# A change to a kernel

A Trainium2 kernel in raw Bass. Each change is traced through the code before it is run; then its result is given, and at the end why.

## The inputs

From the reference program:

~~~python
kernel_name = 'mk_flamingo_gated_d1_seqx_r4_f274e8'
~~~

The reference program's inputs, by name, type and shape:

~~~text
x: float32 [4, 512, 256]
ctx_1024: float32 [4, 512, 256]
g_xattn: float32 [1]
g_ffn: float32 [1]
L0_xattn_igate_kernel: float32 [768, 4]
L0_xattn_igate_bias: float32 [4]
L0_xattn_fgate_kernel: float32 [768, 4]
L0_xattn_fgate_bias: float32 [4]
L0_xattn_outnorm_scale: float32 [256]
L0_ffn_gate_w: float32 [9, 256]
L0_ffn_dyn_gate_w: float32 [8, 128, 256]
L0_ffn_dyn_up_w: float32 [8, 128, 256]
L0_ffn_dyn_down_w: float32 [8, 256, 128]
L0_ffn_sh_gate_w: float32 [1, 512, 256]
L0_ffn_sh_up_w: float32 [1, 512, 256]
L0_ffn_sh_down_w: float32 [1, 256, 512]
~~~

## The kernel

This version passes the check below. Parts that the changes do not touch are left out, as marked.

~~~python
import concourse.bass as bass
from concourse import mybir
from contextlib import ExitStack
def gated_mlstm_moe_block(nc, A, out):
    fp32, f32r, bf16, i32 = (mybir.dt.float32, mybir.dt.float32r, mybir.dt.bfloat16, mybir.dt.int32)
    ALU = mybir.AluOpType
    ACT = mybir.ActivationFunctionType
    AX = mybir.AxisListType
    P = 128
    B, SEQ, HD = 4, 512, 256
    NH, DH = 4, 64
    DA = DH + 1
    NC = SEQ // P
    NT = B * NC
    T = B * SEQ
    KH = HD // P
    E, EI = 8, 128
    SI = 512
    IC = SI // P
    CAP = 320
    EJ = 3
    EROWS = [128, 128, 64]
# ... lines 23 to 28 stand in the diff
    with ctx:
        def sb(name, shape, dt=fp32):
            return ctx.enter_context(nc.sbuf_tensor(name, shape, dt))
        def sem(name):
            return ctx.enter_context(nc.semaphore(name))
        def bank(name):
            return ctx.enter_context(nc.psum_tensor(name, [P, 512], fp32))
        def order(h):
            return (h % 2) * 2 + h // 2
        def bc(ap, axis, n):
            ap = ap.unsqueeze(axis)
            shape = list(ap.shape)
            shape[axis] = n
            return ap.to_broadcast(shape)
        xs = sb("xs", [P, NT, HD])
        v_aug = sb("v_aug", [P, NT, NH, DA])
        kT = sb("kT", [P, KH, T])
        qT = sb("qT", [P, KH, T])
        x2T = sb("x2T", [P, KH, T])
        normed = sb("normed", [P, 2, NC, HD])
        wgu_sh = sb("wgu_sh", [P, 2, KH, SI])
        wd_sh = sb("wd_sh", [P, IC, HD])
        wgu_dyn = sb("wgu_dyn", [P, 2, E, KH, EI])
# ... lines 52 to 58 stand in the diff
        out_scale = sb("out_scale", [P, HD])
        ident = sb("ident", [P, P])
# ... lines 61 to 64 left out
        iota1 = sb("iota1", [P, P], bf16)
# ... lines 66 to 76 left out
        m_half = sb("m_half", [P, 16])
# ... lines 78 to 86 stand in the diff
        dr = sb("dr", [P, NC, NH, P], f32r)
        u_t = sb("u_t", [P, NC, B, NH])
        w_t = sb("w_t", [P, NC, B, NH])
        n_t = sb("n_t", [P, NC, B, NH])
# ... lines 91 to 100 stand in the diff
        st_s = sb("st_s", [P, 16])
# ... lines 102 to 104 left out
        mean = sb("mean", [P, 16])
        var_eps = sb("var_eps", [P, 16])
        rstd = sb("rstd", [P, 16])
        den = sb("den", [P, 16])
# ... lines 109 to 114 stand in the diff
        lsh = sb("lsh", [P, NC, E])
# ... lines 116 to 123 left out
        before = sb("before", [P, NC, E])
# ... lines 125 to 135 left out
        t9 = sb("t9", [P, NC, E + 1])
        e9 = sb("e9", [P, NC, E + 1])
# ... lines 138 to 140 left out
        pk = sb("pk", [P, NC * E])
        onehot = sb("onehot", [P, NC * E, P], bf16)
        val = sb("val", [P, NT * E, NV], bf16)
# ... lines 144 to 146 left out
        slot_w = sb("slot_w", [P, E * EJ])
# ... lines 148 to 154 stand in the diff
        xg = k_flat[:, 0:n_xg].rearrange("p (r j h) -> p r j h", r=XR, j=EJ)
        xgT = k_flat[:, n_xg:n_xg + 2 * KH * CAP].rearrange("p (r k s) -> p r k s", r=2, k=KH)
        ys = q_flat[:, 0:n_ys].rearrange("p (r j h) -> p r j h", r=YR, j=EJ)
        act_d = q_flat[:, n_ys:n_ys + 2 * CAP].rearrange("p (r s) -> p r s", r=2)
# ... lines 159 to 177 stand in the diff
        small_in = sem("small_in")
        w_sh_in = sem("w_sh_in")
        w_dyn_in = sem("w_dyn_in")
        pool_step, dve_step, act_step = sem("pool_step"), sem("dve_step"), sem("act_step")
# ... lines 182 to 185 left out
        gate_w_ready = sem("gate_w_ready")
# ... lines 187 to 194 stand in the diff
        cols_psum, cols_ready = sem("cols_psum"), sem("cols_ready")
        d_psum, dexp_ready = sem("d_psum"), sem("dexp_ready")
        scores_psum = sem("scores_psum")
        c_ready, far_ready, near_psum = sem("c_ready"), sem("far_ready"), sem("near_psum")
# ... lines 199 to 212 stand in the diff
        slots_ready = sem("slots_ready")
# ... lines 214 to 220 left out
        @block.sync
# ... lines 222 to 235 stand in the diff
                    sp.dma_start(out_v[b - 1], xs[:, (b - 1) * NC:b * NC, :]).then_inc(o_stored[b - 1], 16)
            sp.wait_ge(o_ready, NC * B)
            sp.dma_start(out_v[B - 1], xs[:, (B - 1) * NC:B * NC, :]).then_inc(o_stored[B - 1], 16)
            for b in range(B):
                sp.wait_ge(x2_stored[b], 16)
                sp.wait_ge(o_stored[b], 16)
            sp.wait_ge(added, 16 * E * EJ)
        @block.gpsimd
        def _(pool):
            done = [0]
            def step(ins):
                done[0] += 1
                ins.then_inc(pool_step, 1)
                pool.wait_ge(pool_step, done[0])
# ... lines 250 to 265 left out
            pool.affine_select(out=tri_b[:, :], in_=tri_b[:, :], compare_op=ALU.is_ge, fill=0.0, base=0,
                               pattern=[[1, P]], channel_multiplier=-1)
            pool.affine_select(out=causal_b[:, :, :], in_=causal_b[:, :, :], compare_op=ALU.is_ge, fill=NEG, base=0,
                               pattern=[[0, NH], [1, P]], channel_multiplier=-1)
            pool.affine_select(out=tri_e[:, :, :], in_=tri_e[:, :, :], compare_op=ALU.is_gt, fill=0.0, base=0,
# ... lines 271 to 280 stand in the diff
                pool.tensor_tensor(rstd[:, 0:m], var_eps[:, 0:m], m_half[:, 0:m], ALU.pow).then_inc(signal, 1)
# ... lines 282 to 287 left out
            def add_x(b):
                pool.wait_ge(z_ready, b + 1)
                if b == 0:
                    pool.wait_ge(tanh_ready, 1)
                z = heads[:, b % 2, :, :, 0:DH]
# ... lines 293 to 312 stand in the diff
                    pool.wait_ge(xgT_psum, e - XR + 1)
                for j in range(EJ):
                    pool.indirect_dma_start(
                        out=xg[0:EROWS[j], e % XR, j, :], out_offset=None, in_=x2_dram[:, :],
                        in_offset=bass.IndirectOffsetOnAxis(ap=slot_g[0:EROWS[j], e * EJ + j:e * EJ + j + 1], axis=0),
                        bounds_check=T - 1, oob_is_err=False).then_inc(gathered[e % XR], 16)
# ... lines 319 to 340 left out
        def _(act):
            done = [0]
            def step(ins):
                done[0] += 1
# ... lines 345 to 360 stand in the diff
            act.activation(n_row[:, :], mld[:, :], ACT.Exp, scale=-1.0)
# ... lines 362 to 368 left out
            act.wait_ge(small_in, 16 * 5)
            act.activation(tanh_g[:, :], g_pair[:, :], ACT.Tanh).then_inc(tanh_ready, 1)
            def decay(n):
                act.wait_ge(d_psum, n + 1)
# ... lines 373 to 378 stand in the diff
                    act.copy(x2T[:, k, b * SEQ:(b + 1) * SEQ], t_ps[:, :]).then_inc(x2T_ready, 1)
            def copy_route(b):
                act.wait_ge(route_psum, b + 1)
                if b >= 2:
# ... lines 383 to 411 stand in the diff
                    act.wait_ge(du_psum, e - 1)
                act.copy(xgT[:, e % 2, 0, :], s0_ps[:, 0:CAP])
                act.copy(xgT[:, e % 2, 1, :], d_ps[:, 0:CAP]).then_inc(xgT_ready, 1)
# ... lines 415 to 423 left out
            for e in range(E + 1):
                if e < E:
# ... lines 426 to 429 left out
                    act.activation(sig[:, e % 2, 0:CAP], g_ps[:, 0:CAP], ACT.Tanh, scale=0.5).then_inc(dsig_ready, 1)
                if e >= 1:
                    weigh(e - 1)
# ... lines 433 to 439 stand in the diff
                        pe.wait_ge(qT_act if k == 0 else qT_dve, b)
                    for c in range(NC):
# ... lines 442 to 464 stand in the diff
                    pe.transpose(dst[:, c * P:(c + 1) * P], row[:, c * P:(c + 1) * P], ident[:, :])
            pe.wait_ge(decsel_ready, 1)
            pe.matmul(y_ps[:, 0:B * 2 * NC], par_sel[:, :], dec_sel[:, :, :, :].rearrange("p b a c -> p (b a c)"),
# ... lines 468 to 474 stand in the diff
                tok = slice(n * P, (n + 1) * P)
# ... lines 476 to 484 left out
                for h in range(NH):
                    g = slice(DH * (h % 2), DH * (h % 2) + DH)
                    i = h // 2
                    last = pe.matmul(qk_ps[h % 2][:, i * P:(i + 1) * P], kT[g, i, tok], qT[g, i, tok],
# ... lines 489 to 498 stand in the diff
                    pe.wait_ge(c_ready, n + 1)
                    pe.wait_ge(state_ready, n + 1)
# ... lines 501 to 505 left out
                if n + 1 < NT:
                    pe.wait_ge(uv_ready, n + 2)
                    for h in range(NH):
                        g = slice(DH * (h % 2), DH * (h % 2) + DH)
                        last = pe.matmul(kv_ps[g, h // 2, :], v_aug[:, n + 1, h, 0:DH], uv[:, (n + 1) % 2, h, :],
# ... lines 511 to 517 stand in the diff
                    if k >= 1:
                        pe.wait_ge(x2T_ready, KH * b + k)
                    for c in range(NC):
                        last = pe.transpose(t_ps[:, c * P:(c + 1) * P], normed[:, b % 2, c, k * P:(k + 1) * P],
                                            ident[:, :])
                    last.then_inc(x2T_psum, 1)
# ... lines 524 to 531 left out
            def count(b):
# ... lines 533 to 539 left out
# ... lines 540 to 545 stand in the diff
                        m = c * E + e
                        last = pe.matmul(slots_ps[:, e * EJ * NV:(e + 1) * EJ * NV], onehot[:, m, :],
                                         val_j[:, m, :, :].rearrange("p j v -> p (j v)"),
# ... lines 549 to 567 stand in the diff
                    last = pe.matmul(y_ps[:, 0:HD], act_sh[:, b % 2, i, c * P:(c + 1) * P], wd_sh[:, i, :],
                                     start=(i == 0), stop=(i == IC - 1))
                last.then_inc(y_psum, 1)
            for it in range(B + 3):
                for j in range(NC):
# ... lines 573 to 592 stand in the diff
# ... lines 593 to 627 left out
        def _(dve):
            done = [0]
            def step(ins):
                done[0] += 1
                ins.then_inc(dve_step, 1)
                dve.wait_ge(dve_step, done[0])
            def variance(m, width, eps, ready):
# ... lines 635 to 639 left out
# ... lines 640 to 645 stand in the diff
                    last = dve.bn_stats(st[:, c, :], xs[:, b * NC + c, :])
# ... lines 647 to 650 left out
                if b >= 2:
                    dve.wait_ge(qT_psum, KH * (b - 1))
                for c in range(NC):
# ... lines 654 to 663 stand in the diff
# ... lines 664 to 672 left out
# ... lines 673 to 698 stand in the diff
            dve.tensor_tensor(mld[:, :], cs[:, :], m_row[:, :], ALU.add)
            dve.tensor_scalar(negm[:, :], m_row[:, :], -1.0, None, ALU.mult).then_inc(mrow_ready, 1)
# ... lines 701 to 730 left out
            def decay_scores(n):
# ... lines 732 to 736 left out
                for a in range(2):
                    m = slice(a * 2 * P, (a + 1) * 2 * P)
                    last = dve.scalar_tensor_tensor(out=cmat[:, n % 2, m], in0=qk_ps[a], scalar=QSCALE,
# ... lines 740 to 748 stand in the diff
            def new_state(n):
                b, c = divmod(n, NC)
                dve.wait_ge(near_psum, n + 1)
# ... lines 752 to 764 stand in the diff
# ... lines 765 to 773 left out
            def head_stats(b):
# ... lines 775 to 788 left out
# ... lines 789 to 801 stand in the diff
                    last = dve.bn_stats(st[:, c, :], xs[:, b * NC + c, :])
                step(last)
                variance(NC, HD, 1e-5, None)
# ... lines 805 to 816 stand in the diff
# ... lines 817 to 819 left out
                dve.tensor_tensor(lsh[:, :, :], lg, bc(lmax[:, :], 2, E), ALU.subtract).then_inc(lsh_ready, 1)
# ... lines 821 to 862 left out
            def capacity(b):
                dve.wait_ge(csum_psum, b + 1)
                dve.tensor_copy(pos[:, :, :], csum_ps).then_inc(csum_read, 1)
                dve.wait_ge(csum_read, b + 1)
                step(dve.tensor_scalar(l9[:, :, 0:E], pos[:, :, :], float(CAP), None, ALU.is_le))
                step(dve.tensor_tensor(keep9[:, :, 0:E], l9[:, :, 0:E], valid[:, :, :], ALU.mult))
                step(dve.tensor_scalar(l9[:, :, :], keep9[:, :, :], -NEG, NEG, ALU.mult, ALU.add))
# ... lines 870 to 875 stand in the diff
                step(dve.scalar_tensor_tensor(out=tile_j[:, :], in0=pf, scalar=float(2 * P), in1=tile_j[:, :],
# ... lines 877 to 884 stand in the diff
                dve.tensor_reduce(rsum[:, :], e9[:, :, :], AX.X, ALU.add)
                step(dve.tensor_reduce(sdyn[:, :], e9[:, :, 0:E], AX.X, ALU.add))
                step(dve.reciprocal(rsum[:, :], rsum[:, :]))
                step(dve.tensor_scalar(rsum[:, :], rsum[:, :], half_gf[:, :], None, ALU.mult))
                dve.tensor_tensor(w_shared[:, b * NC:(b + 1) * NC], e9[:, :, E], rsum[:, :], ALU.mult)
                step(dve.tensor_tensor(sdyn[:, :], sdyn[:, :], rsum[:, :], ALU.mult))
                step(dve.tensor_tensor(rw[:, :, :], rw[:, :, :], bc(sdyn[:, :], 2, E), ALU.mult))
                step(dve.tensor_tensor(rw[:, :, :], rw[:, :, :], kf, ALU.mult))
                rf = rw[:, :, :].rearrange("p c e -> p (c e)")
                vb = val[:, b * NC * E:(b + 1) * NC * E, :]
                if b >= 1:
                    dve.wait_ge(slots_psum, b)
                step(dve.tensor_copy(vb[:, :, 2], rf))
                step(dve.tensor_tensor(res[:, :], rf, vb[:, :, 2], ALU.subtract))
                step(dve.tensor_copy(vb[:, :, 3], res[:, :]))
                step(dve.tensor_tensor(res[:, :], res[:, :], vb[:, :, 3], ALU.subtract))
# ... lines 901 to 924 stand in the diff
                dve.scalar_tensor_tensor(out=xs[:, n, :], in0=y_ps[:, 0:HD], scalar=w_shared[:, n:n + 1],
                                         in1=xs[:, n, :], op0=ALU.mult, op1=ALU.add).then_inc(o_ready, 1)
# ... lines 927 to 955 stand in the diff
# ... lines 956 to 972 left out
def kernel(**inputs):
# ... lines 974 to 976 left out
    a = {k: np.asarray(v) for k, v in inputs.items()}
# ... lines 978 to 1006 stand in the diff
~~~

## The check

Each version is built for the chip and then run in the instruction-level simulator with its race detector on. The run must end, and the outputs must be finite and agree with the reference within bounds. A version can fail by a data race, a semaphore race, a deadlock, NaN or inf, wrong values, a read of memory that it has not written, or a refusal by the build. The simulator fills memory that was never written with NaN and refuses most reads of bytes that still belong to an earlier tile.

## Change 1, to the kernel above

~~~diff
--- before.py
+++ after.py
@@ -23,6 +23,8 @@
     NV = 5
     XR, YR = 3, 2
     EMPTY = 4096.0
+    HS = SEQ // 2
+    NG = IC * 2
     QSCALE = float(DH) ** -0.5
     NEG = -1.0e30
     ctx = ExitStack()
@@ -52,7 +54,8 @@
         wd_dyn = sb("wd_dyn", [P, E, HD])
         w_route = sb("w_route", [P, KH, E + 1])
         w_gates = sb("w_gates", [P, 3 * KH, 2 * NH])
-        b_gates = sb("b_gates", [P, 2 * NH])
+        b_rows = sb("b_rows", [P, 2])
+        w_rows = sb("w_rows", [P, 2 * KH, 2, 8, NH])
         g_pair = sb("g_pair", [P, 2])
         tanh_g = sb("tanh_g", [P, 2])
         half_gf = sb("half_gf", [P, 1])
@@ -78,9 +81,9 @@
         act_sh = sb("act_sh", [P, 2, IC, SEQ])
         fmin, fabs, fexp, u_row, w_row, n_row, av, av_lo = (act_sh[:, i // IC, i % IC, :] for i in range(2 * IC))
         ones_row, av_hi = fexp, fabs.bitcast(f32r)
-        a_row = sb("a_row", [P, SEQ])
+        sig = sb("sig", [P, 2, SEQ])
+        a_row, negm = sig[:, 0, :], sig[:, 1, :]
         m_row = sb("m_row", [P, SEQ])
-        negm = sb("negm", [P, SEQ])
         dec_row = sb("dec_row", [P, NC])
         dec_sel = sb("dec_sel", [P, B, 2, NC])
         dl = sb("dl", [P, SEQ], f32r)
@@ -91,10 +94,10 @@
         dec_t = sb("dec_t", [P, B, 2, NC])
         dexp = sb("dexp", [P, 2, NH * P])
         cmat = sb("cmat", [P, 2, NH * P])
-        gate_tok = dexp[:, :, :].rearrange("p q (c r) -> p q c r", c=NC)
+        gi_row, gf_row = dexp[:, 0, :], dexp[:, 1, :]
         cs, mld = cmat[:, 0, :], cmat[:, 1, :]
         uv = sb("uv", [P, 2, NH, DA])
-        state = sb("state", [P, 2, 2, DA])
+        state = sb("state", [P, 2, 2, 2 * DA])
         far = sb("far", [P, 2, NH, DA])
         heads = sb("heads", [P, 2, NC, NH, DA])
         st = sb("st", [P, 16, 6])
@@ -109,6 +112,9 @@
         rden = sb("rden", [P, 16])
         rden2 = sb("rden2", [P, 16])
         hscale = sb("hscale", [P, 16])
+        hshift = sb("hshift", [P, 16])
+        scale2 = sb("scale2", [P, NC])
+        shift2 = sb("shift2", [P, NC])
         logit = sb("logit", [P, 2, NC, E + 1])
         lmax = sb("lmax", [P, NC])
         labs = sb("labs", [P, NC, E])
@@ -148,7 +154,6 @@
         slot_id = sb("slot_id", [P, E * EJ])
         slot_s = sb("slot_s", [P, E * EJ], i32)
         slot_g = sb("slot_g", [P, E * EJ], i32)
-        sig = sb("sig", [P, 2, SEQ])
         k_flat = kT[:, :, :].rearrange("p k t -> p (k t)")
         q_flat = qT[:, :, :].rearrange("p k t -> p (k t)")
         n_xg, n_ys = XR * EJ * HD, YR * EJ * HD
@@ -159,19 +164,21 @@
         s0_ps, s1_ps, d_ps, h_ps, t_ps, g_ps, u_ps, y_ps = (
             bank(s) for s in ("s0_ps", "s1_ps", "d_ps", "h_ps", "t_ps", "g_ps", "u_ps", "y_ps"))
         qk_ps = [s_[:, 0:2 * P] for s_ in (s0_ps, s1_ps)]
-        far_ps = [s_[:, 2 * P:2 * P + 2 * DA].rearrange("p (i d) -> p i d", i=2) for s_ in (s0_ps, s1_ps)]
+        far_ps = [s_[:, 2 * P:2 * P + 2 * DA] for s_ in (s0_ps, s1_ps)]
         kv_ps = h_ps[:, NH * DA:NH * DA + 2 * DA].rearrange("p (a d) -> p a d", a=2)
+        gate_ps = [g_ps, u_ps, y_ps, h_ps]
+        gu_ps = [g_ps, u_ps]
         near_ps = h_ps[:, 0:NH * DA].rearrange("p (h d) -> p h d", h=NH)
         route_ps = t_ps[:, 0:NC * (E + 1)].rearrange("p (c e) -> p c e", c=NC)
         csum_ps = t_ps[:, 64:64 + NC * E].rearrange("p (c e) -> p c e", c=NC)
         slots_ps = t_ps[:, 128:128 + E * EJ * NV]
         x2_dram = nc.dram_tensor("x2_rows", (T, HD), fp32, kind="Internal").ap()
-        x_v = A["x"].rearrange("(b c p) h -> b p c h", c=NC, p=P)
-        v_v = A["ctx"].rearrange("(n p) (h d) -> n p h d", p=P, h=NH)
+        x_v = A["x"].rearrange("p (b c) h -> b p c h", c=NC)
+        v_v = A["ctx"].rearrange("p (b c) (h d) -> b p (c h) d", c=NC, h=NH)
         kT_v = A["ctxT"].rearrange("(k p) (b s) -> b p k s", p=P, s=SEQ)
-        x2_v = x2_dram.rearrange("(b c p) h -> b p c h", c=NC, p=P)
-        out_v = out.rearrange("b (c p) h -> b p c h", p=P)
-        out_rows = out.rearrange("b s h -> (b s) h")
+        x2_v = x2_dram.rearrange("(p b c) h -> b p c h", c=NC, b=B)
+        out_v = out.rearrange("p (b c) h -> b p c h", c=NC)
+        out_rows = out.rearrange("p n h -> (p n) h")
         x_in = [sem(f"x_in{b}") for b in range(B)]
         k_in = sem("k_in")
         v_in = sem("v_in")
@@ -187,8 +194,8 @@
         var1_ready, rstd1_ready = sem("var1_ready"), sem("rstd1_ready")
         q_ready = sem("q_ready")
         qT_psum, qT_act, qT_dve = sem("qT_psum"), sem("qT_act"), sem("qT_dve")
-        gates_psum, gates_tok, gates_rows = sem("gates_psum"), sem("gates_tok"), sem("gates_rows")
-        fabs_ready, softplus_ready = sem("fabs_ready"), sem("softplus_ready")
+        gates_psum, gf_ready, gi_ready = sem("gates_psum"), sem("gf_ready"), sem("gi_ready")
+        softplus_ready = sem("softplus_ready")
         mrow_ready, exps_ready = sem("mrow_ready"), sem("exps_ready")
         drows_ready = sem("drows_ready")
         decsel_ready = sem("decsel_ready")
@@ -199,14 +206,16 @@
         uv_ready, state_ready, heads_ready = sem("uv_ready"), sem("state_ready"), sem("heads_ready")
         hvar_ready, hrstd_ready, z_ready, x1_ready = (
             sem("hvar_ready"), sem("hrstd_ready"), sem("z_ready"), sem("x1_ready"))
+        hscale_ready, scale2_ready = sem("hscale_ready"), sem("scale2_ready")
         var2_ready, rstd2_ready, x2_ready = sem("var2_ready"), sem("rstd2_ready"), sem("x2_ready")
         x2T_psum, x2T_ready = sem("x2T_psum"), sem("x2T_ready")
         route_psum, route_read = sem("route_psum"), sem("route_read")
         lsh_ready, ex_ready = sem("lsh_ready"), sem("ex_ready")
         valid_ready, csum_psum, csum_read = sem("valid_ready"), sem("csum_psum"), sem("csum_read")
         t9_ready, e9_ready = sem("t9_ready"), sem("e9_ready")
+        pk_ready, val_ready = sem("pk_ready"), sem("val_ready")
         onehot_ready, slots_psum, slots_read = sem("onehot_ready"), sem("slots_psum"), sem("slots_read")
-        g_psum, u_psum, sig_ready, act_ready = sem("g_psum"), sem("u_psum"), sem("sig_ready"), sem("act_ready")
+        gu_psum, sig_ready, act_ready = sem("gu_psum"), sem("sig_ready"), sem("act_ready")
         y_psum, o_ready = sem("y_psum"), sem("o_ready")
         x2_stored = [sem(f"x2_stored{b}") for b in range(B)]
         o_stored = [sem(f"o_stored{b}") for b in range(B)]
@@ -222,14 +231,16 @@
         def _(sp):
             for b in range(B):
                 sp.dma_start(xs[:, b * NC:(b + 1) * NC, :], x_v[b]).then_inc(x_in[b], 16)
-            for b in range(B):
                 sp.dma_start(kT[:, :, b * SEQ:(b + 1) * SEQ], kT_v[b]).then_inc(k_in, 16)
+            for b in range(B):
+                sp.dma_start(v_aug[:, b * NC:(b + 1) * NC, :, 0:DH].rearrange("p c h d -> p (c h) d"),
+                             v_v[b]).then_inc(v_in, 16)
             sp.dma_start(wgu_sh[:, :, :, :], A["wgu_sh"]).then_inc(w_sh_in, 16)
             sp.dma_start(wd_sh[:, :, :], A["wd_sh"]).then_inc(w_sh_in, 16)
             sp.dma_start(wgu_dyn[:, :, :, :, :], A["wgu_dyn"]).then_inc(w_dyn_in, 16)
             sp.dma_start(wd_dyn[:, :, :], A["wd_dyn"]).then_inc(w_dyn_in, 16)
             for b in range(B):
-                sp.wait_ge(x2_ready, NC * (b + 1))
+                sp.wait_ge(x2_ready, b + 1)
                 sp.dma_start(x2_v[b], normed[:, b % 2, :, :]).then_inc(x2_stored[b], 16)
                 if b >= 1:
                     sp.wait_ge(o_ready, NC * b)
@@ -271,10 +282,10 @@
                                pattern=[[1, E], [-1, E]], channel_multiplier=0)
             pool.iota(iota1[:, :], pattern=[[1, P]], base=1, channel_multiplier=0,
                       allow_small_or_imprecise_dtypes=True)
-            pool.iota(val[:, :, 0:1], pattern=[[0, NT * E], [0, 1]], base=0, channel_multiplier=1,
+            pool.iota(val[:, :, 0:1], pattern=[[0, NT * E], [0, 1]], base=-int(EMPTY), channel_multiplier=NT,
                       allow_small_or_imprecise_dtypes=True)
-            pool.iota(val[:, :, 1:2].rearrange("p (n e) v -> p n (e v)", e=E), pattern=[[P, NT], [0, E]],
-                      base=-int(EMPTY), channel_multiplier=0,
+            pool.iota(val[:, :, 1:2].rearrange("p (n e) v -> p n (e v)", e=E), pattern=[[1, NT], [0, E]],
+                      base=0, channel_multiplier=0,
                       allow_small_or_imprecise_dtypes=True).then_inc(consts_ready, 1)
             def rsqrt(m, ready, count, signal):
                 pool.wait_ge(ready, count)
@@ -293,20 +304,31 @@
                 xb = xs[:, b * NC:(b + 1) * NC, :].rearrange("p c (h d) -> p c h d", h=NH)
                 step(pool.tensor_tensor(z, z, bc(out_scale[:, :].rearrange("p (h d) -> p h d", h=NH), 1, NC), ALU.mult))
                 pool.tensor_tensor(xb, z, xb, ALU.add).then_inc(x1_ready, 1)
+            def one_hots(b):
+                pool.wait_ge(pk_ready, b + 1)
+                if b >= 1:
+                    pool.wait_ge(slots_psum, b)
+                for m in range(NC * E):
+                    last = pool.tensor_scalar(onehot[:, m, :], iota1[:, :], pk[:, m:m + 1], None, ALU.is_equal)
+                last.then_inc(onehot_ready, 1)
             for b in range(B):
                 rsqrt(NC, var1_ready, b + 1, rstd1_ready)
             pool.wait_ge(cols_ready, 1)
-            pool.wait_ge(v_in, 16 * NT)
+            pool.wait_ge(v_in, 16 * B)
             pool.wait_ge(ones_ready, 1)
-            for n in range(NT + NC):
+            for n in range(NT + 2 * NC):
                 if n < NT:
                     scaled_v(n)
-                if n >= NC and n % NC == 0:
+                if n >= 2 * NC and n % NC == 2:
+                    one_hots(n // NC - 2)
+                if NC <= n < NT + NC and n % NC == 0:
                     b = n // NC - 1
                     rsqrt(NC * NH, hvar_ready, b + 1, hrstd_ready)
-                if n >= NC and n % NC == 1:
+                if NC <= n < NT + NC and n % NC == 1:
                     b = n // NC - 1
                     add_x(b)
+                if NC <= n < NT + NC and n % NC == 2:
+                    b = n // NC - 1
                     rsqrt(NC, var2_ready, b + 1, rstd2_ready)
             def gather(e):
                 if e >= XR:
@@ -345,16 +367,18 @@
                 ins.then_inc(act_step, 1)
                 act.wait_ge(act_step, done[0])
             act.dma_start(w_gates[:, :, :], A["w_gates"]).then_inc(small_in, 16)
-            act.dma_start(b_gates[:, :], A["b_gates"].partition_broadcast(P)).then_inc(small_in, 16)
+            act.dma_start(b_rows[:, :], A["b_rows"]).then_inc(small_in, 16)
             act.dma_start(g_pair[:, :], A["g_pair"].partition_broadcast(P)).then_inc(small_in, 16)
             act.dma_start(out_scale[:, :], A["out_scale"].partition_broadcast(P)).then_inc(small_in, 16)
             act.dma_start(w_route[:, :, :], A["w_route"]).then_inc(small_in, 16)
-            for n in range(NT):
-                act.dma_start(v_aug[:, n, :, 0:DH], v_v[n]).then_inc(v_in, 16)
             for b in range(B):
                 act.wait_ge(qT_psum, 2 * b + 1)
                 act.copy(qT[:, 0, b * SEQ:(b + 1) * SEQ], s0_ps[:, :]).then_inc(qT_act, 1)
-            act.wait_ge(fabs_ready, 1)
+            for b in range(B):
+                act.wait_ge(gates_psum, b + 1)
+                act.copy(gf_row[32 * b:32 * b + 32, :], gate_ps[b][32:64, :]).then_inc(gf_ready, 1)
+            act.wait_ge(gf_ready, B)
+            step(act.activation(fabs[:, :], gf_row[:, :], ACT.Abs, bias=b_rows[:, 1:2]))
             step(act.activation(fexp[:, :], fabs[:, :], ACT.Exp, scale=-1.0))
             act.activation(fabs[:, :], fexp[:, :], ACT.Ln, bias=1.0).then_inc(softplus_ready, 1)
             act.wait_ge(mrow_ready, 1)
@@ -373,6 +397,22 @@
                 if n >= 2:
                     act.wait_ge(c_ready, n - 1)
                 act.activation(dexp[:, n % 2, :], d_ps[:, :], ACT.Exp).then_inc(dexp_ready, 1)
+            def norm_heads(b):
+                hb = heads[:, b % 2, :, :, :].rearrange("p c h d -> p (c h) d")
+                act.wait_ge(hscale_ready, b + 1)
+                for g in range(NC * NH):
+                    last = act.activation(hb[:, g, 0:DH], hb[:, g, 0:DH], ACT.Identity, scale=hscale[:, g:g + 1],
+                                          bias=hshift[:, g:g + 1])
+                last.then_inc(z_ready, 1)
+            def norm_rows(b):
+                act.wait_ge(scale2_ready, b + 1)
+                if b >= 2:
+                    act.wait_ge(x2_stored[b - 2], 16)
+                    act.wait_ge(x2T_psum, KH * (b - 1))
+                for c in range(NC):
+                    last = act.activation(normed[:, b % 2, c, :], xs[:, b * NC + c, :], ACT.Identity,
+                                          scale=scale2[:, c:c + 1], bias=shift2[:, c:c + 1])
+                last.then_inc(x2_ready, 1)
             def copy_x2T(b):
                 for k in range(KH):
                     act.wait_ge(x2T_psum, KH * b + k + 1)
@@ -383,29 +423,34 @@
                     act.wait_ge(t9_ready, b - 1)
                 act.copy(logit[:, b % 2, :, :], route_ps).then_inc(route_read, 1)
             def gate_sigmoid(b, i):
-                m = IC * b + i
-                act.wait_ge(g_psum, m + 1)
+                m = NG * b + i
+                act.wait_ge(gu_psum, m + 1)
                 if m >= 2:
                     act.wait_ge(act_ready, m - 1)
-                act.activation(sig[:, m % 2, :], g_ps[:, :], ACT.Tanh, scale=0.5).then_inc(sig_ready, 1)
+                act.activation(sig[:, m % 2, 0:HS], gu_ps[m % 2][:, 0:HS], ACT.Tanh, scale=0.5).then_inc(sig_ready, 1)
             for it in range(B + 3):
                 for j in range(NC):
                     n = NC * it + j
+                    b = it - 2
                     if it < B:
                         decay(n)
+                    if 2 <= it <= B + 1:
+                        gate_sigmoid(b, 2 * j)
+                    if 1 <= it <= B and j == 0:
+                        norm_heads(it - 1)
                     if 1 <= it <= B and j == 2:
+                        norm_rows(it - 1)
+                    if 1 <= it <= B and j == 3:
                         copy_x2T(it - 1)
-                    if 1 <= it <= B and j == 3:
                         copy_route(it - 1)
                     if 2 <= it <= B + 1:
-                        b = it - 2
+                        if j == 1:
+                            act.wait_ge(t9_ready, b + 1)
+                            act.activation(e9[:, :, :], t9[:, :, :], ACT.Exp).then_inc(e9_ready, 1)
+                        gate_sigmoid(b, 2 * j + 1)
                         if j == 0:
                             act.wait_ge(lsh_ready, b + 1)
                             act.activation(ex[:, :, :], lsh[:, :, :], ACT.Exp).then_inc(ex_ready, 1)
-                        if j == 2:
-                            act.wait_ge(t9_ready, b + 1)
-                            act.activation(e9[:, :, :], t9[:, :, :], ACT.Exp).then_inc(e9_ready, 1)
-                        gate_sigmoid(b, j)
             def copy_xgT(e):
                 act.wait_ge(xgT_psum, e + 1)
                 if e >= 2:
@@ -433,7 +478,14 @@
         @block.tensor
         def _(pe):
             pe.wait_ge(consts_ready, 1)
-            for b in range(B):
+            pe.wait_ge(gate_w_ready, 1)
+            pe.wait_ge(k_in, 16 * B)
+            def gates_k(b):
+                for m in range(KH):
+                    pe.matmul(gate_ps[b][0:64, :], w_rows[:, KH + m, :, :, :].rearrange("p q j h -> p (q j h)"),
+                              kT[:, m, b * SEQ:(b + 1) * SEQ], start=(m == 0), stop=False)
+            for b in range(B):
+                gates_k(b)
                 pe.wait_ge(q_ready, b + 1)
                 for k, dst in ((0, s0_ps), (1, d_ps)):
                     if b >= 1:
@@ -442,23 +494,13 @@
                         last = pe.transpose(dst[:, c * P:(c + 1) * P], normed[:, b % 2, c, k * P:(k + 1) * P],
                                             ident[:, :])
                     last.then_inc(qT_psum, 1)
-            pe.wait_ge(gate_w_ready, 1)
-            pe.wait_ge(k_in, 16 * B)
             for b in range(B):
                 pe.wait_ge(qT_act, b + 1)
                 pe.wait_ge(qT_dve, b + 1)
-                for n in range(b * NC, (b + 1) * NC):
-                    s = slice(n * P, (n + 1) * P)
-                    for m in range(2 * KH):
-                        src = qT if m < KH else kT
-                        last = pe.matmul(t_ps[:, n * 2 * NH:(n + 1) * 2 * NH], src[:, m % KH, s], w_gates[:, m, :],
-                                         start=(m == 0), stop=(m == 2 * KH - 1))
-            last.then_inc(gates_psum, 1)
-            pe.wait_ge(gates_tok, 1)
-            for q, dst in ((1, u_ps), (0, g_ps)):
-                for c in range(NC):
-                    last = pe.transpose(dst[:, c * P:(c + 1) * P], gate_tok[:, q, c, :], ident[:, :])
-                last.then_inc(gates_rows, 1)
+                for m in range(KH):
+                    last = pe.matmul(gate_ps[b][0:64, :], w_rows[:, m, :, :, :].rearrange("p q j h -> p (q j h)"),
+                                     qT[:, m, b * SEQ:(b + 1) * SEQ], start=False, stop=(m == KH - 1))
+                last.then_inc(gates_psum, 1)
             pe.wait_ge(exps_ready, 1)
             for row, dst, c0 in ((u_row, s0_ps, 0), (w_row, d_ps, 1), (n_row, h_ps, 0)):
                 for c in range(c0, NC):
@@ -468,7 +510,7 @@
                       start=True, stop=True).then_inc(cols_psum, 1)
             pe.wait_ge(drows_ready, 1)
             pe.wait_ge(cols_ready, 1)
-            pe.wait_ge(v_in, 16 * NT)
+            pe.wait_ge(v_in, 16 * B)
             pe.wait_ge(ones_ready, 1)
             def scores(n):
                 b, c = divmod(n, NC)
@@ -489,10 +531,8 @@
                                      start=True, stop=True)
                 if c > 0:
                     pe.wait_ge(state_ready, n)
-                    for h in range(NH):
-                        g = slice(DH * (h % 2), DH * (h % 2) + DH)
-                        last = pe.matmul(far_ps[h % 2][:, h // 2, :], qT[g, h // 2, tok],
-                                         state[g, (n - 1) % 2, h // 2, :], start=True, stop=True)
+                    for i in range(2):
+                        last = pe.matmul(far_ps[i], qT[:, i, tok], state[:, (n - 1) % 2, i, :], start=True, stop=True)
                 last.then_inc(scores_psum, 1)
             def near(n):
                 if n >= 0:
@@ -511,7 +551,7 @@
                                          start=True, stop=True)
                 last.then_inc(near_psum, 1)
             def transpose_x2(b):
-                pe.wait_ge(x2_ready, NC * (b + 1))
+                pe.wait_ge(x2_ready, b + 1)
                 if b >= 1:
                     pe.wait_ge(csum_read, b)
                 for k in range(KH):
@@ -540,6 +580,7 @@
                 pe.matmul(csum_ps, tri_b[:, :], valid_b[:, :, :], start=False, stop=True).then_inc(csum_psum, 1)
             def list_slots(b):
                 pe.wait_ge(onehot_ready, b + 1)
+                pe.wait_ge(val_ready, EJ * (b + 1))
                 pe.wait_ge(route_read, min(b + 2, B))
                 for e in range(E):
                     for c in range(NC):
@@ -549,19 +590,19 @@
                                          start=(c == 0), stop=(c == NC - 1))
                 last.then_inc(slots_psum, 1)
             def gate_up(b, i):
-                m = IC * b + i
-                s = slice(b * SEQ, (b + 1) * SEQ)
+                m = NG * b + i
+                s = slice(b * SEQ + (i % 2) * HS, b * SEQ + (i % 2 + 1) * HS)
                 if m == 0:
                     pe.wait_ge(w_sh_in, 32)
-                for w, dst, signal in ((0, g_ps, g_psum), (1, u_ps, u_psum)):
-                    if m >= 1:
-                        pe.wait_ge(act_ready, m)
+                if m >= 2:
+                    pe.wait_ge(act_ready, m - 1)
+                for w in range(2):
                     for k in range(KH):
-                        last = pe.matmul(dst[:, :], wgu_sh[:, w, k, i * P:(i + 1) * P], x2T[:, k, s],
-                                         start=(k == 0), stop=(k == KH - 1))
-                    last.then_inc(signal, 1)
+                        last = pe.matmul(gu_ps[m % 2][:, w * HS:(w + 1) * HS], wgu_sh[:, w, k, (i // 2) * P:(i // 2 + 1) * P],
+                                         x2T[:, k, s], start=(k == 0), stop=(k == KH - 1))
+                last.then_inc(gu_psum, 1)
             def down(b, c):
-                pe.wait_ge(act_ready, IC * (b + 1))
+                pe.wait_ge(act_ready, NG * (b + 1))
                 if b * NC + c >= 1:
                     pe.wait_ge(o_ready, b * NC + c)
                 for i in range(IC):
@@ -573,20 +614,22 @@
                     n = NC * it + j
                     if it < B:
                         scores(n)
+                    if 2 <= it <= B + 1:
+                        gate_up(it - 2, 2 * j)
                     if n <= NT:
                         near(n - 1)
+                    if 1 <= it <= B and j == 3:
+                        transpose_x2(it - 1)
                     if 2 <= it <= B + 1:
+                        gate_up(it - 2, 2 * j + 1)
                         if j == 1:
                             count(it - 2)
-                        gate_up(it - 2, j)
-                    if 1 <= it <= B and j == 2:
-                        transpose_x2(it - 1)
+                    if 3 <= it <= B + 2:
+                        down(it - 3, j)
                     if 1 <= it <= B and j == 3:
                         route(it - 1)
                     if 2 <= it <= B + 1 and j == 3:
                         list_slots(it - 2)
-                    if 3 <= it <= B + 2:
-                        down(it - 3, j)
             def spread(e):
                 pe.wait_ge(gathered[e % XR], 16 * EJ * (e // XR + 1))
                 if e >= 1:
@@ -640,6 +683,14 @@
                 step(dve.scalar_tensor_tensor(out=st_d2[:, 0:m], in0=st_d[:, 0:m], scalar=0.25, in1=st_d[:, 0:m],
                                               op0=ALU.mult, op1=ALU.mult))
             dve.memset(v_aug[:, :, :, DH:DA].rearrange("p n h d -> p (n h d)"), 1.0).then_inc(ones_ready, 1)
+            dve.memset(state[:, :, :, :].rearrange("p r i d -> p (r i d)"), 0.0)
+            dve.wait_ge(small_in, 16 * 5)
+            for m in range(KH):
+                for q in range(2):
+                    wq, wk, wv = (bc(w_gates[:, m + KH * i, q * NH:(q + 1) * NH], 1, 8) for i in range(3))
+                    dve.tensor_copy(w_rows[:, m, q, :, :], wq)
+                    last = dve.tensor_tensor(w_rows[:, KH + m, q, :, :], wk, wv, ALU.add)
+            last.then_inc(gate_w_ready, 1)
             for b in range(B):
                 dve.wait_ge(x_in[b], 16)
                 for c in range(NC):
@@ -654,10 +705,6 @@
                     last = dve.tensor_scalar(normed[:, b % 2, c, :], xs[:, b * NC + c, :], mean[:, c:c + 1],
                                              rstd[:, c:c + 1], ALU.subtract, ALU.mult)
                 last.then_inc(q_ready, 1)
-                if b == 0:
-                    dve.wait_ge(small_in, 16 * 5)
-                    dve.tensor_tensor(w_gates[:, KH:2 * KH, :], w_gates[:, KH:2 * KH, :], w_gates[:, 2 * KH:3 * KH, :],
-                                      ALU.add).then_inc(gate_w_ready, 1)
                 dve.wait_ge(qT_psum, KH * b + 2)
                 dve.tensor_copy(qT[:, 1, b * SEQ:(b + 1) * SEQ], d_ps[:, :]).then_inc(qT_dve, 1)
             dve.wait_ge(consts_ready, 1)
@@ -673,26 +720,17 @@
             step(dve.tensor_tensor(parity[:, :], head_of[:, 0:2], head_of[:, 2:4], ALU.add))
             for a in range(2):
                 dve.tensor_copy(par_sel[:, a * DH:(a + 1) * DH], parity[:, a:a + 1].to_broadcast([P, DH]))
-            dve.wait_ge(gates_psum, 1)
-            gp = t_ps[:, 0:NT * 2 * NH].rearrange("p (b c q h) -> p c q b h", c=NC, q=2, h=NH)
-            for c in range(NC):
-                for q in range(2):
-                    last = dve.tensor_tensor(
-                        gate_tok[:, q, c, :].rearrange("p (b j h) -> p b j h", j=8, h=NH),
-                        bc(gp[:, c, q, :, :], 2, 8),
-                        bc(bc(b_gates[:, q * NH:(q + 1) * NH], 1, 8), 1, B), ALU.add)
-            last.then_inc(gates_tok, 1)
-            dve.wait_ge(gates_rows, 1)
-            dve.tensor_scalar(fmin[:, :], u_ps[:, :], 0.0, None, ALU.min)
-            step(dve.tensor_copy(w_row[:, :], u_ps[:, :]))
-            dve.scalar_tensor_tensor(out=fabs[:, :], in0=w_row[:, :], scalar=-1.0, in1=w_row[:, :],
-                                     op0=ALU.mult, op1=ALU.max).then_inc(fabs_ready, 1)
+            for b in range(B):
+                dve.wait_ge(gf_ready, b + 1)
+                dve.tensor_copy(gi_row[32 * b:32 * b + 32, :], gate_ps[b][0:32, :]).then_inc(gi_ready, 1)
+            dve.wait_ge(gi_ready, B)
+            step(dve.tensor_scalar(fmin[:, :], gf_row[:, :], b_rows[:, 1:2], 0.0, ALU.add, ALU.min))
             dve.wait_ge(softplus_ready, 1)
             dve.memset(ones_row[:, :], 1.0)
             step(dve.tensor_tensor(fmin[:, :], fmin[:, :], fabs[:, :], ALU.subtract))
             step(dve.tensor_tensor_scan(cs[:, :], ones_row[:, :], fmin[:, :], 0.0, ALU.mult, ALU.add))
-            dve.wait_ge(gates_rows, 2)
-            step(dve.tensor_tensor(a_row[:, :], g_ps[:, :], cs[:, :], ALU.subtract))
+            step(dve.scalar_tensor_tensor(out=a_row[:, :], in0=gi_row[:, :], scalar=b_rows[:, 0:1], in1=cs[:, :],
+                                          op0=ALU.add, op1=ALU.subtract))
             step(dve.tensor_tensor_scan(m_row[:, :], ones_row[:, :], a_row[:, :], -3.0e38, ALU.mult, ALU.max))
             dve.tensor_tensor(dec_row[:, 1:NC], m_row[:, P - 1:(NC - 1) * P:P], m_row[:, 2 * P - 1:NC * P:P],
                               ALU.subtract)
@@ -740,9 +778,10 @@
                                                     in1=dexp[:, n % 2, m], op0=ALU.mult, op1=ALU.mult)
                 last.then_inc(c_ready, 1)
                 if c > 0:
-                    for a in range(2):
-                        last = dve.tensor_tensor(far[:, n % 2, a:NH:2, :], far_ps[a], bc(w_t[:, c, b, a:NH:2], 2, DA),
-                                                 ALU.mult)
+                    for i in range(2):
+                        last = dve.tensor_tensor(far[:, n % 2, 2 * i:2 * i + 2, :],
+                                                 far_ps[i].rearrange("p (h d) -> p h d", h=2),
+                                                 bc(w_t[:, c, b, 2 * i:2 * i + 2], 2, DA), ALU.mult)
                     last.then_inc(far_ready, 1)
                 else:
                     dve.memset(far[:, n % 2, :, :], 0.0).then_inc(far_ready, 1)
@@ -752,13 +791,18 @@
                 if n >= 2:
                     dve.wait_ge(scores_psum, n)
                 if c == 0 or c == NC - 1:
-                    dve.tensor_copy(state[:, n % 2, :, :], kv_ps).then_inc(state_ready, 1)
+                    for a in range(2):
+                        g, d = slice(DH * a, DH * a + DH), slice(DA * a, DA * a + DA)
+                        last = dve.tensor_copy(state[g, n % 2, :, d], kv_ps[g, :, :])
+                    last.then_inc(state_ready, 1)
                 else:
                     dve.wait_ge(state_ready, n)
-                    for a in range(2):
-                        last = dve.scalar_tensor_tensor(
-                            out=state[:, n % 2, a, :], in0=state[:, (n - 1) % 2, a, :], scalar=dec_t[:, b, a, c:c + 1],
-                            in1=kv_ps[:, a, :], op0=ALU.mult, op1=ALU.add)
+                    for i in range(2):
+                        for a in range(2):
+                            g, d = slice(DH * a, DH * a + DH), slice(DA * a, DA * a + DA)
+                            last = dve.scalar_tensor_tensor(
+                                out=state[g, n % 2, i, d], in0=state[g, (n - 1) % 2, i, d],
+                                scalar=dec_t[g, b, i, c:c + 1], in1=kv_ps[g, i, :], op0=ALU.mult, op1=ALU.add)
                     last.then_inc(state_ready, 1)
             def join(n):
                 b, c = divmod(n, NC)
@@ -789,13 +833,12 @@
                 step(dve.tensor_tensor(st_v[:, :], st_v[:, :], rden2[:, :], ALU.mult))
                 dve.tensor_scalar(var_eps[:, :], st_v[:, :], 1e-6, None, ALU.add).then_inc(hvar_ready, 1)
             def head_norm(b):
-                hb = heads[:, b % 2, :, :, :].rearrange("p c h d -> p (c h) d")
                 dve.wait_ge(hrstd_ready, b + 1)
+                if b >= 1:
+                    dve.wait_ge(z_ready, b)
                 step(dve.tensor_tensor(hscale[:, :], rstd[:, :], rden[:, :], ALU.mult))
-                for g in range(NC * NH):
-                    last = dve.tensor_scalar(hb[:, g, 0:DH], hb[:, g, 0:DH],
-                                             mean[:, g:g + 1], hscale[:, g:g + 1], ALU.subtract, ALU.mult)
-                last.then_inc(z_ready, 1)
+                dve.scalar_tensor_tensor(out=hshift[:, :], in0=mean[:, :], scalar=-1.0, in1=hscale[:, :],
+                                         op0=ALU.mult, op1=ALU.mult).then_inc(hscale_ready, 1)
             def norm2_stats(b):
                 dve.wait_ge(x1_ready, b + 1)
                 for c in range(NC):
@@ -805,12 +848,11 @@
                 dve.tensor_tensor(var_eps[:, 0:NC], st_v[:, 0:NC], st_d2[:, 0:NC], ALU.add).then_inc(var2_ready, 1)
             def norm2(b):
                 dve.wait_ge(rstd2_ready, b + 1)
-                if b >= 2:
-                    dve.wait_ge(x2_stored[b - 2], 16)
-                    dve.wait_ge(x2T_psum, KH * (b - 1))
-                for c in range(NC):
-                    dve.tensor_scalar(normed[:, b % 2, c, :], xs[:, b * NC + c, :], mean[:, c:c + 1],
-                                      rstd[:, c:c + 1], ALU.subtract, ALU.mult).then_inc(x2_ready, 1)
+                if b >= 1:
+                    dve.wait_ge(x2_ready, b)
+                dve.tensor_copy(scale2[:, :], rstd[:, 0:NC])
+                dve.scalar_tensor_tensor(out=shift2[:, :], in0=mean[:, 0:NC], scalar=-1.0, in1=rstd[:, 0:NC],
+                                         op0=ALU.mult, op1=ALU.mult).then_inc(scale2_ready, 1)
             def choose(b):
                 lg = logit[:, b % 2, :, 0:E]
                 pq = "p (c i) j -> p c i j"
@@ -870,6 +912,8 @@
                 step(dve.tensor_tensor(l9[:, :, :], l9[:, :, :], logit[:, b % 2, :, :], ALU.add))
                 step(dve.tensor_reduce(lmax[:, :], l9[:, :, :], AX.X, ALU.max))
                 dve.tensor_tensor(t9[:, :, :], l9[:, :, :], bc(lmax[:, :], 2, E + 1), ALU.subtract).then_inc(t9_ready, 1)
+                if b >= 1:
+                    dve.wait_ge(onehot_ready, b)
                 kf = keep9[:, :, 0:E]
                 pf = pos[:, :, :].rearrange("p c e -> p (c e)")
                 step(dve.tensor_scalar(tile_j[:, :], pf, float(P), None, ALU.is_gt))
@@ -877,8 +921,8 @@
                                               op0=ALU.is_gt, op1=ALU.add))
                 step(dve.scalar_tensor_tensor(out=pk[:, :], in0=tile_j[:, :], scalar=-float(P), in1=pf,
                                               op0=ALU.mult, op1=ALU.add))
-                step(dve.tensor_tensor(pk[:, :].rearrange("p (c e) -> p c e", c=NC),
-                                       pk[:, :].rearrange("p (c e) -> p c e", c=NC), kf, ALU.mult))
+                dve.tensor_tensor(pk[:, :].rearrange("p (c e) -> p c e", c=NC),
+                                  pk[:, :].rearrange("p (c e) -> p c e", c=NC), kf, ALU.mult).then_inc(pk_ready, 1)
             def weights(b):
                 kf = keep9[:, :, 0:E]
                 dve.wait_ge(e9_ready, b + 1)
@@ -901,24 +945,22 @@
                 step(dve.tensor_copy(vb[:, :, 4], res[:, :]))
                 for j in range(EJ):
                     dve.scalar_tensor_tensor(out=val_j[:, :, j, :], in0=bc(tile_j[:, :], 2, NV), scalar=float(j),
-                                             in1=vb, op0=ALU.is_equal, op1=ALU.mult)
-                for m in range(NC * E):
-                    last = dve.tensor_scalar(onehot[:, m, :], iota1[:, :], pk[:, m:m + 1], None, ALU.is_equal)
-                last.then_inc(onehot_ready, 1)
+                                             in1=vb, op0=ALU.is_equal,
+                                             op1=ALU.mult).then_inc(val_ready, 1)
             def add_slots(b):
                 dve.wait_ge(slots_psum, b + 1)
                 sf = slots[:, :, :, :].rearrange("p e j v -> p (e j v)")
                 dve.tensor_tensor(sf, sf, slots_ps, ALU.add).then_inc(slots_read, 1)
                 dve.wait_ge(slots_read, b + 1)
             def silu_mul(b, i):
-                m = IC * b + i
+                m = NG * b + i
                 dve.wait_ge(sig_ready, m + 1)
                 if b >= 2 and i == 0:
                     dve.wait_ge(y_psum, NC * (b - 1))
-                step(dve.scalar_tensor_tensor(out=sig[:, m % 2, :], in0=sig[:, m % 2, :], scalar=1.0, in1=g_ps[:, :],
-                                              op0=ALU.add, op1=ALU.mult))
-                dve.wait_ge(u_psum, m + 1)
-                dve.tensor_tensor(act_sh[:, b % 2, i, :], sig[:, m % 2, :], u_ps[:, :], ALU.mult).then_inc(act_ready, 1)
+                step(dve.scalar_tensor_tensor(out=sig[:, m % 2, 0:HS], in0=sig[:, m % 2, 0:HS], scalar=1.0,
+                                              in1=gu_ps[m % 2][:, 0:HS], op0=ALU.add, op1=ALU.mult))
+                dve.tensor_tensor(act_sh[:, b % 2, i // 2, (i % 2) * HS:(i % 2 + 1) * HS], sig[:, m % 2, 0:HS],
+                                  gu_ps[m % 2][:, HS:2 * HS], ALU.mult).then_inc(act_ready, 1)
             def shared_out(b, c):
                 n = b * NC + c
                 dve.wait_ge(y_psum, n + 1)
@@ -927,29 +969,31 @@
             for it in range(B + 3):
                 for j in range(NC):
                     n = NC * it + j
+                    b = it - 2
                     if it < B:
                         decay_scores(n)
                     if 1 <= n <= NT:
                         join(n - 1)
                     if it < B:
                         new_state(n)
+                    if 2 <= it <= B + 1:
+                        silu_mul(b, 2 * j)
                     if 1 <= it <= B:
                         if j == 0:
                             head_stats(it - 1)
                             head_norm(it - 1)
-                        if j == 1:
+                        if j == 2:
                             norm2_stats(it - 1)
                             norm2(it - 1)
                     if 2 <= it <= B + 1:
                         if j == 0:
-                            choose(it - 2)
+                            choose(b)
                         if j == 1:
-                            capacity(it - 2)
-                        if j == 2:
-                            weights(it - 2)
-                        silu_mul(it - 2, j)
+                            capacity(b)
+                            weights(b)
+                        silu_mul(b, 2 * j + 1)
                         if j == 3:
-                            add_slots(it - 2)
+                            add_slots(b)
                     if 3 <= it <= B + 2:
                         shared_out(it - 3, j)
                     if it == B + 1 and j == 3:
@@ -978,29 +1022,29 @@
     P, KH = 128, 2
     def lay(t):
         return np.ascontiguousarray(t)
-    x = a["x"].reshape(2048, 256)
-    ctx = a["ctx_1024"].reshape(2048, 256)
+    x = a["x"].reshape(16, P, 256).transpose(1, 0, 2)
+    ctx = a["ctx_1024"].reshape(16, P, 256).transpose(1, 0, 2)
     sh = np.stack([a["L0_ffn_sh_gate_w"][0], a["L0_ffn_sh_up_w"][0]])
     dyn = np.stack([a["L0_ffn_dyn_gate_w"], a["L0_ffn_dyn_up_w"]])
     gates = np.concatenate([a["L0_xattn_igate_kernel"], a["L0_xattn_fgate_kernel"]], axis=1)
     laid = {
         "x": lay(x),
         "ctx": lay(ctx),
-        "ctxT": lay(ctx.T),
+        "ctxT": lay(a["ctx_1024"].reshape(2048, 256).T),
         "wgu_sh": lay(sh.reshape(2, 512, KH, P).transpose(3, 0, 2, 1)),
         "wd_sh": lay(a["L0_ffn_sh_down_w"][0].reshape(256, 4, P).transpose(2, 1, 0)),
         "wgu_dyn": lay(dyn.reshape(2, 8, P, KH, P).transpose(4, 0, 1, 3, 2)),
         "wd_dyn": lay(a["L0_ffn_dyn_down_w"].transpose(2, 0, 1)),
         "w_route": lay(a["L0_ffn_gate_w"].reshape(9, KH, P).transpose(2, 1, 0)),
         "w_gates": lay(gates.reshape(3 * KH, P, 8).transpose(1, 0, 2)),
-        "b_gates": lay(np.concatenate([a["L0_xattn_igate_bias"], a["L0_xattn_fgate_bias"]])),
+        "b_rows": lay(np.tile(np.stack([a["L0_xattn_igate_bias"], a["L0_xattn_fgate_bias"]], axis=1), (32, 1))),
         "g_pair": lay(np.concatenate([a["g_xattn"], a["g_ffn"]])),
         "out_scale": lay(a["L0_xattn_outnorm_scale"]),
     }
     nc = bacc.Bacc("TRN2", target_bir_lowering=False, num_devices=1)
     fp32 = mybir.dt.float32
     aps = {k: nc.dram_tensor(f"in_{k}", v.shape, fp32, kind="ExternalInput").ap() for k, v in laid.items()}
-    out = nc.dram_tensor("out_rows", (4, 512, 256), fp32, kind="ExternalOutput").ap()
+    out = nc.dram_tensor("out_rows", (P, 16, 256), fp32, kind="ExternalOutput").ap()
     gated_mlstm_moe_block(nc, aps, out)
     r = run(nc, [{f"in_{k}": v for k, v in laid.items()}], core_ids=[0])
-    return r.results[0]["out_rows"]
+    return r.results[0]["out_rows"].transpose(1, 0, 2).reshape(4, 512, 256)
~~~

### Trace

1. The hunks in order.
 - Constants `HS`=256 and `NG`=8.
 - `b_rows` and `w_rows` replace `b_gates`.
 - `a_row`/`negm` become views of `sig`; `gi_row`/`gf_row` become views of `dexp`.
 - `state` grows to 2*DA columns.
 - `hshift`, `scale2`, `shift2` are new.
 - PSUM views `far_ps`, `gate_ps`, `gu_ps`; DRAM layout becomes p-major.
 - Semaphores `gf_ready`, `gi_ready`, `hscale_ready`, `scale2_ready`, `pk_ready`, `val_ready`, `gu_psum`.
 - SP: load order, `v_aug` in B loads, `x2_ready` count.
 - Pool: `val` iotas, `one_hots`, loop to 24.
 - ACT: gate copies, `norm_heads`, `norm_rows`, half-width sigmoids, new order.
 - PE: gate rows by matmul, paired far product, half-width `gate_up`, new order.
 - DVE: `w_rows`, gate rows, block-diagonal state, shifts, moved stages.
 - Host: layouts and the final transpose.

2. Token layout. `x` is [128,16,256], with x[p,n] = token 128n+p. `x2_v` uses "(p b c) h", so its row is 16p+4b+c = 16p+n; `out_rows` "(p n) h" gives the same row. Do the ids agree? `val` column 0 is 16p-4096, column 1 is n, sum 16p+n-4096. The tile is bf16: column 0 runs from -4096 to -2064 in multiples of 16, the bf16 spacing in that range; n ≤ 15 is exact. An empty slot is still 0 in both columns, as before. The final `transpose(1, 0, 2).reshape(4, 512, 256)` restores token order. Ids are exact.

3. Load counts. `small_in` still has five loads (80). `v_in` has 4 loads, and both waits read `16 * B` = 64. `k_in` is waited at its full 64. The merge "p c h d -> p (c h) d" on `v_aug` has h step 65 and c step 260 = 4·65, so it is legal.

4. Gate rows. `w_rows[:, m, q]` holds Wq and `[:, KH + m, q]` holds Wk+Wv, each repeated 8 times over h. Output row 32q+4j+h; block b lands at 32b+4j+h. `b_rows` tiles (4,2) 32 times, so its row is p%4 = h. It matches.
 Is `w_rows` complete before PE reads it? The last DVE add increments `gate_w_ready`, and PE waits on it first. DVE waits `small_in` 80 before that, and needs nothing from PE.

5. Gate accumulation. `gates_k(b)` opens g, u, y, h banks with start=True; the qT transposes between go to s0 and d. The later matmuls use start=False in an undisturbed bank. The Trainium skill's PSUM page confines a first-matmul clear to its own bank and quadrants, so the partial sums survive.
 ACT copies rows 32:64 after `gates_psum` b+1; DVE copies rows 0:32 after `gf_ready` b+1. The two engines do not meet in a bank, and starts are 0/32/64/96.
 Who orders `b_rows` for ACT's Abs? ACT's own later `small_in` wait comes too late, but `gates_psum` follows `gate_w_ready`, which follows DVE's `small_in` wait. Closed. `fmin` = min(gf+b, 0) and `a_row` = gi+b-cs keep the formula.

6. Aliases. `gi_row`/`gf_row` are last read before `mrow_ready`; ACT writes `dexp` only after `d_psum`, and PE's `exps_ready` wait lies before that. `sig` is first written at it=2 after `gu_psum` 1, behind PE's `drows_ready` and `exps_ready` waits; `negm` and `a_row` are setup inputs to those rows. Some reader lines are left out; the printed ones are ordered.

7. State. Do the off-diagonal blocks hold NaN? `dve.memset(state...)` fills both slots, and updates write only `[g, n % 2, i, d]` with d = 65a..65a+64. For i=1 the product gives columns 0:65 = head 2 and 65:130 = head 3; `far[..., 2:4]` and `w_t[..., 2:4]` use those heads. `dec_t[g, b, i, c]` is the old index with i named a. Columns 256..385 stay in the bank. Slot reuse keeps `scores_psum` ≥ n.
 PE reads the zero block after `gate_w_ready`, incremented by a later DVE instruction. Clean.

8. Head norm. `hshift` = -mean·hscale, and Identity gives (x-mean)·hscale. Overwriting `hscale` waits `z_ready` b; overwriting `scale2`/`shift2` waits `x2_ready` b. ACT's `normed[:, 0]` write at b=0 against the q transposes: DVE waited `qT_psum` 8 before it could increment `scale2_ready`. For b=2, `x2_stored[0]` and `x2T_psum` 2 are waited. `x2_ready` now counts one per b, and both readers use b+1.

9. One-hots on Pool. n=10,14,18,22 give b=0..3. Does Pool block a needed step? At n=10, `scaled_v(10)` comes first, so near(9) gets its `uv_ready` 11. Then `pk_ready` 1 comes from DVE it=2 j=1, before DVE asks for `rstd2` at j=2. At n=18 `pk_ready` 3 comes from it=4 j=1, again before j=2; n=22 needs it=5 j=1 and `slots_psum` 3 from it=4.
 Overwrites: `pk` and `tile_j` wait `onehot_ready` b; `onehot` waits `slots_psum` b; `val_j` waits `slots_psum` b. PE waits `val_ready` 3(b+1), three increments each. Pool's own `iota1` is ordered through `pk_ready`, since DVE waited `consts_ready`. Operands are SBUF only.

10. Shared expert halves. m=0 uses `g_ps`, m=1 `u_ps`. Gate columns are 0:256, up columns 256:512; the second start=True clears bits, not data, of the finished gate half. At m=2 PE waits `act_ready` 1; at m=31, 30. `sig` reuse waits m-1. `act_sh[:, b % 2, i // 2, half]` gives all four 512-wide rows, and `down` waits 8(b+1).

11. Deadlock walk, it=2. j=0: PE gate_up 0 and 1 need nothing; ACT sigmoid 0, `norm_heads(1)` (from DVE `head_norm(1)`), sigmoid 1, ex; DVE silu 0, head work, choose, silu 1. j=1: PE gate_up 3 waits `act_ready` 2, already given, then count; DVE capacity gives t9, ACT e9, DVE weights, silu 3. j=3: transpose_x2(1) after `norm_rows(1)`; gate_up 7 waits 6, given at j=2; route(1), then ACT copy_route and sigmoid 7. At it=3 j=3, `down(0,3)` before route(2) waits `o_ready` 3 from j=2. At it=5 the same order holds without scores. No cycle.

12. The `t_ps` bank. transpose_x2(2) waits `csum_read` 2, which DVE gives after `add_slots(0)`. count(1) follows `choose(1)`, also after it. The ACT reads are covered by `x2T_ready` and `route_read`.

13. Space. `negm` and `a_row` free 4096 bytes; the additions are about 1024 + 1040 + 100 bytes. It shrinks.

14. The riskiest new access is Pool's read of `pk` and write of `onehot`, closed by `onehot_ready` b on DVE and `slots_psum` b on Pool. A residual doubt is whether Pool's is_equal `tensor_scalar` and the left-out users of changed names build. The forecast is a pass.

Verdict before the run: it passes the check (chance of passing: 80 in 100).

### Result

The version passed the check.

## Why change 1 passed

A near version failed with a data race:

~~~text
RaceCondition: Single-core race (core 0)
READ(act_sh) without proper synchronization with prior op WRITE(act_sh) which is DVE instruction #89, but this READ is only synchronized with DVE instructions through #88.
Prior Instruction I-2133 : DVE TensorScalarPtr wait:S[gi_ready]>=4 out=[dt.float32@act_sh_set:[[4096, 128], [1, 512]]] in=[dt.float32@dexp_set+512:[[1024, 128], [1, 512]], dt.float32@b_rows_set+1:[[2, 128], [1, 1]], 0] op0=AluOpType.add reverse0=False op1=AluOpType.min reverse1=False apply_transpose=False is_tensor_scalar_addr=False is_scalar_tensor_tensor=False is_tensor_tensor_scan=False negate_second_output=False 
[cut]
~~~

From that version to this one:

~~~diff
--- before.py
+++ after.py
@@ -328,4 +328,6 @@
                     b = n // NC - 1
                     add_x(b)
+                if NC <= n < NT + NC and n % NC == 2:
+                    b = n // NC - 1
                     rsqrt(NC, var2_ready, b + 1, rstd2_ready)
             def gather(e):
@@ -723,5 +725,5 @@
                 dve.tensor_copy(gi_row[32 * b:32 * b + 32, :], gate_ps[b][0:32, :]).then_inc(gi_ready, 1)
             dve.wait_ge(gi_ready, B)
-            dve.tensor_scalar(fmin[:, :], gf_row[:, :], b_rows[:, 1:2], 0.0, ALU.add, ALU.min)
+            step(dve.tensor_scalar(fmin[:, :], gf_row[:, :], b_rows[:, 1:2], 0.0, ALU.add, ALU.min))
             dve.wait_ge(softplus_ready, 1)
             dve.memset(ones_row[:, :], 1.0)
~~~

Change 1 removes the old `w_row` copy. There `dve.tensor_scalar(fmin[:, :], u_ps[:, :], 0.0, None, ALU.min)` had no wait of its own, but `step(dve.tensor_copy(w_row[:, :], u_ps[:, :]))` followed it. A wait on that later DVE increment also covered the earlier write.

In the new code nothing else on DVE steps before `fmin` is read. Between come `dve.wait_ge(softplus_ready, 1)`, which tracks ACT's Ln, and a memset of `ones_row` with no increment. ACT waits for no DVE increment at or after the write of `fmin` before its Ln, so that wait says nothing about DVE's write. The line that closes it is `step(dve.tensor_scalar(fmin[:, :], gf_row[:, :], b_rows[:, 1:2], 0.0, ALU.add, ALU.min))`.

The near version lacks this `step`, and it also runs Pool's `rsqrt(NC, var2_ready, b + 1, rstd2_ready)` in the `n % NC == 1` slot instead of `n % NC == 2`; the message concerns only the first difference. It names the write: I-2133, `wait:S[gi_ready]>=4`, add then min, DVE instruction #89, with the reader synchronized only through #88. The printed part does not name the reader; it is likely the subtraction of `fabs` from `fmin`.

The deciding rule comes from the message: a read on VectorE of what VectorE wrote needs a wait or an explicit drain that covers the write. The Trainium skill's VectorE page agrees that the pipeline flush does not make a same-engine read-after-write safe. It also measured one intervening DVE op as removing the staleness, and the memset stands there, so harm on a chip is doubtful (not run).

The trace in hindsight. No step examined the place that the near version broke. Step 5 treats `fmin` only as a formula ("keep the formula") and never asks what orders its write before the DVE subtraction. The pass was reached through steps 4 to 12, which close the other main risks: gate accumulation, state blocks, one-hots, half-width buffers and the queue order.

Step 11 is false in "PE gate_up 0 and 1 need nothing": m=0 executes `pe.wait_ge(w_sh_in, 32)`, met by the two SP weight loads.

Step 9 rests on the left-out body of `scaled_v` for "gets its `uv_ready` 11", and step 6 on unprinted readers. The result settles step 14's doubt about the build of Pool's is_equal and the left-out users of changed names.

To carry over. When a change removes a stepped instruction on VectorE, check which earlier unstepped writes its wait also covered, and whether each later same-engine reader still has a wait or an explicit drain that reaches them; a wait on another engine's semaphore does so only if that engine had waited, directly or through other engines, for a VectorE increment at or after the write.
